# A change to a kernel

A Trainium2 kernel in raw Bass. Each change is traced through the code before it is run; then its result is given, and at the end why.

## The inputs

The reference program's inputs, by name, type and shape:

~~~text
x: float32 [4, 512, 512]
ctx_512: float32 [4, 512, 128]
L0_xattn_W0: float32 [8, 128, 64]
L0_xattn_a_self0: float32 [8, 64]
L0_xattn_a_neigh0: float32 [8, 64]
L0_xattn_b0: float32 [8, 64]
L0_xattn_W1: float32 [8, 512, 64]
L0_xattn_a_self1: float32 [8, 64]
L0_xattn_a_neigh1: float32 [8, 64]
L0_xattn_b1: float32 [8, 64]
L0_ffn_gate_w: float32 [8, 512]
L0_ffn_gate_proj: float32 [8, 352, 512]
L0_ffn_up_proj: float32 [8, 352, 512]
L0_ffn_down_proj: float32 [8, 512, 352]
L1_xattn_W_k: float32 [128, 128]
L1_xattn_b_k: float32 [128]
L1_xattn_ln_gamma: float32 [512]
L1_xattn_ln_beta: float32 [512]
L1_ffn_w_gate: float32 [512, 2048]
L1_ffn_w_up: float32 [512, 2048]
L1_ffn_w_down: float32 [2048, 512]
~~~

## The kernel

This version passes the check below. Parts that the changes do not touch are left out, as marked.

~~~python
from contextlib import ExitStack
from itertools import islice
import concourse.bass as bass
from concourse import mybir
F32 = mybir.dt.float32
F32R = mybir.dt.float32r
BF16 = mybir.dt.bfloat16
I32 = mybir.dt.int32
ALU = mybir.AluOpType
ACT = mybir.ActivationFunctionType
AX = mybir.AxisListType
P = 128
B, N, D = 4, 512, 512
T = B * N // P
TB = N // P
# ... lines 16 to 42 left out
        self.eng, self.sem, self.n = eng, sem, 0
# ... lines 44 to 51 left out
class Norm:
    def __init__(self, tag, sb, sem, X, ident, negh, banks, buffers=2):
        self.X, self.ident, self.negh, self.banks, self.nb = X, ident, negh, banks, buffers
        self.stats = sb(tag + "stats", [P, TB, 6], F32)
        self.mv = sb(tag + "mean_var", [P, T, 2], F32)
        self.ve = sb(tag + "var_eps", [P, T], F32)
# ... lines 58 to 60 left out
        self.var_ready = sem(tag + "var_ready")
# ... lines 62 to 66 left out
    def dve_stats(self, chain, c):
# ... lines 68 to 73 left out
        chain.eng.tensor_scalar(self.ve[:, TB * c:TB * c + TB], self.mv[:, TB * c:TB * c + TB, 1], EPS, None,
                                ALU.add).then_inc(self.var_ready, 1)
    def pool_rstd(self, eng, c):
        eng.wait_ge(self.var_ready, c + 1)
        s = slice(TB * c, TB * c + TB)
        eng.tensor_tensor(self.rstd[:, s], self.ve[:, s], self.negh[:, 0:TB], ALU.pow).then_inc(self.rstd_ready, 1)
    def dve_stats_for_act(self, chain, c):
# ... lines 81 to 87 left out
        chain.eng.tensor_scalar(self.nmean[:, s], self.mv[:, s, 0], -1.0, None, ALU.mult)
        chain.eng.tensor_scalar(self.ve[:, s], self.mv[:, s, 1], EPS, None, ALU.add).then_inc(self.var_ready, 1)
    def pool_rstd_for_act(self, eng, c):
        eng.wait_ge(self.var_ready, c + 1)
        s = slice(TB * c, TB * c + TB)
        eng.tensor_tensor(self.rstd[:, s], self.ve[:, s], self.negh[:, 0:TB], ALU.pow).then_inc(self.rstd_ready, 1)
        eng.wait_ge(self.rstd_ready, 2 * c + 1)
        eng.tensor_tensor(self.nmean[:, s], self.nmean[:, s], self.rstd[:, s], ALU.mult).then_inc(self.rstd_ready, 1)
    def act_norm(self, eng, t):
# ... lines 97 to 100 left out
        eng.activation(self.xn[:, t % self.nb, :], self.X[:, t, :], ACT.Identity, bias=self.nmean[:, t:t + 1],
                       scale=self.rstd[:, t:t + 1]).then_inc(self.xn_ready, 1)
    def dve_norm(self, eng, t):
# ... lines 104 to 107 left out
        eng.tensor_scalar(self.xn[:, t % self.nb, :], self.X[:, t, :], self.mv[:, t, 0:1], self.rstd[:, t:t + 1],
                          ALU.subtract, ALU.mult).then_inc(self.xn_ready, 1)
    def pe_turn(self, eng, t):
        k = len(self.banks)
        bank = self.banks[t % k]
        eng.wait_ge(self.xn_ready, t + 1)
        if t >= k:
            eng.wait_ge(self.lo_done, t - k + 1)
        for d in range(DC):
            ins = eng.transpose(bank[:, P * d:P * d + P], self.xn[:, t % self.nb, P * d:P * d + P], self.ident[:, :])
        ins.then_inc(self.turned, 1)
# ... lines 119 to 125 left out
def gat_one_hot(nc, outer, dram):
    X, ident, negh, flag = outer["X"], outer["ident"], outer["negh"], outer["flag"]
    with ExitStack() as ctx:
        def sb(name, shape, dt=F32):
            return ctx.enter_context(nc.sbuf_tensor("g_" + name, shape, dt))
# ... lines 131 to 146 left out
        ve = sb("var_eps", [P, T])
# ... lines 148 to 181 left out
        var_ready, rstd_ready = sem("ga_var_ready"), sem("ga_rstd_ready")
# ... lines 183 to 192 left out
        with nc.Block() as block:
# ... lines 194 to 209 left out
            def _(pool):
                pool.memset(ident[:, :], 0.0).then_inc(pool_const, 1)
                pool.memset(negh[:, :], -0.5).then_inc(pool_const, 1)
# ... lines 213 to 215 left out
                def rstd_of(b):
                    pool.wait_ge(var_ready, b + 1)
                    s = slice(TB * b, TB * b + TB)
                    pool.tensor_tensor(rstd[:, s], ve[:, s], negh[:, 0:TB], ALU.pow).then_inc(rstd_ready, 1)
# ... lines 220 to 315 left out
            def _(act):
# ... lines 317 to 333 left out
                def elu_parts(b, fc):
# ... lines 335 to 338 left out
                    act.activation(ebuf[:, j % 2, :], HBANK[j % 2], ACT.Exp, bias=b0_col[:, fc:fc + 1])
                    act.activation(rbuf[:, j % 2, :], HBANK[j % 2], ACT.Relu, bias=b0_col[:, fc:fc + 1]).then_inc(h_act, 1)
# ... lines 341 to 347 left out
                def z_exp_of(b, n):
                    t = TB * b + n
                    act.wait_ge(ring_free, 2 * TB * b + TB + n + 1)
                    act.activation(zexp[:, t % 2, :], zbuf[:, t % 2, :], ACT.Exp).then_inc(z_exp, 1)
# ... lines 352 to 373 left out
            def _(dve):
                chain = Chain(dve, dve_chain)
                dve.wait_ge(pool_const, 3)
                def norm_stats(b):
# ... lines 378 to 384 left out
                    dve.tensor_scalar(ve[:, TB * b:TB * b + TB], mv[:, TB * b:TB * b + TB, 1], EPS, None,
                                      ALU.add).then_inc(var_ready, 1)
                def one_hot(t):
# ... lines 388 to 392 left out
                    chain.link(dve.tensor_scalar(a, X[:, t, :], mv[:, t, 0:1], rstd[:, t:t + 1], ALU.subtract,
                                                 ALU.mult))
# ... lines 395 to 403 left out
                def bound_part(layer):
# ... lines 405 to 408 left out
                    for k in ([0] if layer == 0 else range(1, 1 + DC)):
                        ins = dve.tensor_tensor(w_raw[:, k, :], w_raw[:, k, :], att[:, 0, :], ALU.mult)
# ... lines 411 to 479 left out
                chain.link(dve.tensor_scalar(tops[:, :, :], top[:, :, 0:2], MASK, None, ALU.mult))
# ... lines 481 to 487 left out
                chain.link(dve.tensor_tensor(hw[:, :], hcol[:, :], wmax[:, 1:1 + DC], ALU.mult))
# ... lines 489 to 495 left out
                chain.link(dve.tensor_tensor(red[:, 4:5], red[:, 1:2], red[:, 2:3], ALU.mult))
                chain.link(dve.tensor_scalar(red[:, 5:7], red[:, 3:5], BOUND_MAX, None, ALU.is_le))
                chain.link(dve.tensor_tensor(red[:, 5:6], red[:, 5:6], red[:, 6:7], ALU.mult))
                chain.link(dve.tensor_tensor(red[:, 5:6], red[:, 5:6], red[:, 0:1], ALU.mult))
# ... lines 500 to 504 left out
        self.eng, self.sem, self.per, self.turn, self.n = eng, sem, per, turn, 0
# ... lines 506 to 511 left out
def gat_general(nc, outer, dram):
    X, ident, negh, ps = (outer[k] for k in ("X", "ident", "negh", "ps"))
    with ExitStack() as ctx:
        def sb(name, shape, dt=F32):
            return ctx.enter_context(nc.sbuf_tensor("gg_" + name, shape, dt))
# ... lines 517 to 524 left out
        bias = sb("bias", [P, 2, D])
# ... lines 526 to 541 left out
        nmax = sb("nmax", [P, 1])
# ... lines 543 to 546 left out
        head_const, var_ready, rstd_ready, chain0 = sem("head_const"), sem("var_ready"), sem("rstd_ready"), sem("chain0")
# ... lines 548 to 551 left out
        with nc.Block() as block:
            @block.sync
            def _(sp):
# ... lines 555 to 558 left out
                for layer in range(2):
# ... lines 560 to 562 left out
                    sp.dma_start(bias[:, layer, :], dram[f"b{layer}"].broadcast_to([P, D])).then_inc(ld, 16)
            @block.gpsimd
            def _(pool):
# ... lines 566 to 569 left out
                pool.wait_ge(var_ready, 1)
                for c in range(B):
                    s = slice(TB * c, TB * c + TB)
                    pool.tensor_tensor(rstd[:, s], rstd[:, s], negh[:, 0:TB], ALU.pow).then_inc(rstd_ready, 1)
# ... lines 574 to 611 left out
            def _(act):
                for layer in range(2):
                    q = L[layer]
                    with act.Fori(0, T) as t:
                        with act.Fori(0, H) as h:
                            n = t * H + h
                            act.wait_ge(q["sc_ready"], n + 1)
                            act.activation(al[:, :], sc[:, :], ACT.Exp, bias=nmax[:, 0:1],
                                           accum_out=den[:, 0:1]).then_inc(q["al_ready"], 1)
                        act.wait_ge(q["z_ready"], t + 1)
                        act.activation(ez[:, :], ez[:, :], ACT.Exp).then_inc(q["ez_ready"], 1)
            @block.vector
            def _(dve):
# ... lines 625 to 630 left out
                dve.tensor_scalar(rstd[:, :], mv[:, :, 1], EPS, None, ALU.add).then_inc(var_ready, 1)
                dve.wait_ge(rstd_ready, B)
                for layer in range(2):
                    q = L[layer]
                    src, chunks = (cT, 1) if layer == 0 else (hT, DC)
                    with dve.Fori(0, T) as t:
# ... lines 637 to 640 left out
                        lc.link(dve.tensor_tensor(tmp[:, :], ps[:, 0, :], att[:, layer, 0, :], ALU.mult))
                        lc.link(dve.tensor_reduce(s_self[:, bass.ds(t, 1), :], tmp[:, :].rearrange("p (h o) -> p h o", h=H),
                                                  AX.X, ALU.add))
                        lc.link(dve.tensor_tensor(tmp[:, :], ps[:, 0, :], att[:, layer, 1, :], ALU.mult))
                        lc.link(dve.tensor_reduce(s_neigh[:, :], tmp[:, :].rearrange("p (h o) -> p h o", h=H), AX.X,
                                                  ALU.add))
                        dve.sem_inc(q["neigh_ready"], 1)
# ... lines 648 to 650 left out
                    with dve.Fori(0, B) as b:
# ... lines 652 to 656 left out
                        with dve.Fori(0, TB) as i:
# ... lines 658 to 660 left out
                            lc.link(dve.tensor_scalar(mask[:, :], X[:, bass.ds(t, 1), :], mv[:, bass.ds(t, 1), 0],
                                                      rstd[:, bass.ds(t, 1)], ALU.subtract, ALU.mult))
                            lc.link(dve.tensor_scalar(mask[:, :], mask[:, :], -1.0, None, ALU.add))
                            dve.tensor_scalar(mask[:, :], mask[:, :], MASK, None, ALU.mult).then_inc(q["mask_ready"], 1)
                            lc.end()
                            with dve.Fori(0, H) as h:
# ... lines 667 to 671 left out
                                lc.link(dve.scalar_tensor_tensor(out=sc[:, :], in0=sc[:, :], scalar=SLOPE, in1=sc[:, :],
                                                                 op0=ALU.mult, op1=ALU.max))
                                lc.link(dve.tensor_tensor(sc[:, :], sc[:, :], mask[:, :], ALU.add))
                                dve.tensor_reduce(nmax[:, 0:1], sc[:, :], AX.X, ALU.max,
# ... lines 676 to 681 left out
                                lc.link(dve.tensor_scalar(z[:, bass.ds(h * FO, FO)], ps[:, 4, 0:FO], den[:, 0:1], None,
                                                          ALU.mult))
# ... lines 684 to 686 left out
                            lc.link(dve.tensor_tensor(z[:, :], z[:, :], bias[:, layer, :], ALU.add))
# ... lines 688 to 703 left out
class Units:
# ... lines 705 to 712 left out
        sem = outer["sem"]
# ... lines 714 to 794 left out
    def dve_hid(self, dve, u, c, r, sg, out):
        dve.wait_ge(self.silu, self.at(u, c, r) + 1)
        k = self.bank(c, r)
        dve.tensor_tensor(out, sg[:, k, :], self.UP[k], ALU.mult).then_inc(self.hid_made, 1)
    def dve_wait_acc(self, dve, u, c, i):
        dve.wait_ge(self.acc_done, 16 * u + (4 * c + i + 1))
def route(nc, outer, dram):
    X, ident, negh, ps, sem, rt = (outer[k] for k in ("X", "ident", "negh", "ps", "sem", "route"))
    J = 2 * T
    XN = 4
    with ExitStack() as ctx:
        def sb(name, shape, dt=F32):
            return ctx.enter_context(nc.sbuf_tensor("r_" + name, shape, dt))
# ... lines 808 to 846 left out
        norm = Norm("r_", sb, sem, X, ident, negh, [ps[:, 0, :], ps[:, 1, :]], XN)
# ... lines 848 to 854 left out
        with nc.Block() as block:
            @block.sync
            def _(sp):
                sp.dma_start(gw_raw[:, :, :], dram["gate_w"]).then_inc(ld_gw, 16)
                for t in range(T):
                    sp.wait_ge(norm.xn_ready, t + 1)
                    sp.dma_start(rt["xn_dram"][P * t:P * t + P, :], norm.xn[:, t % XN, :]).then_inc(xn_stored[t % XN], 16)
# ... lines 862 to 864 left out
            def _(pool):
# ... lines 866 to 875 left out
                for c in range(B):
                    norm.pool_rstd(pool, c)
# ... lines 878 to 884 left out
            def _(pe):
                for c in range(B):
                    for i in range(TB):
                        norm.pe_turn(pe, TB * c + i)
                    pe.wait_ge(norm.lo_done, TB * (c + 1))
# ... lines 890 to 912 left out
            def _(act):
                act.wait_ge(ld_gw, 16)
                act.copy(gw_hi[:, :, :], gw_raw[:, :, :]).then_inc(gw_hi_done, 1)
                for c in range(B):
                    for i in range(TB):
                        if i == 0 and c >= 1:
                            act.wait_ge(lg_done, c)
                        norm.act_hi(act, TB * c + i, x_hi[:, :, P * i:P * i + P])
# ... lines 921 to 928 left out
                act.activation(ex[:, :, :], lg[:, :, :], ACT.Exp).then_inc(exped, 1)
            @block.vector
            def _(dve):
# ... lines 932 to 938 left out
                norm.dve_stats(chain, 0)
                for c in range(B):
                    if c + 1 < B:
                        norm.dve_stats(chain, c + 1)
                    for i in range(TB + 1):
                        t = TB * c + i
                        if i < TB:
                            if t >= XN:
                                dve.wait_ge(xn_stored[t % XN], 16 * (t // XN))
                            norm.dve_norm(dve, t)
                        if i >= 1:
                            norm.dve_lo(dve, t - 1, x_hi[:, :, P * (i - 1):P * i], x_lo[:, :, P * (i - 1):P * i])
# ... lines 951 to 959 left out
                link(dve.tensor_tensor(eq[:, :, :, :], eq[:, :, :, :],
                                       before_e[:, :, :].unsqueeze(1).broadcast_to([P, T, E, E]), ALU.mult))
# ... lines 962 to 966 left out
                link(dve.tensor_tensor(ex[:, :, :], keep[:, :, :], ex[:, :, :], ALU.mult))
                link(dve.tensor_reduce(den[:, :], ex[:, :, :], AX.X, ALU.add))
                link(dve.reciprocal(den[:, :], den[:, :]))
                link(dve.tensor_tensor(tw[:, :, :], ex[:, :, :], per_e(den[:, :]), ALU.mult))
                link(dve.tensor_copy(iota_f[:, :], iota_i[:, :]))
                link(dve.tensor_copy(tok_f[:, :], tok_i[:, :]))
                link(dve.tensor_scalar(steps[:, :], iota_f[:, 0:T], float(P), None, ALU.mult))
# ... lines 974 to 995 left out
                link(dve.tensor_scalar(cumb[:, z, :], start[:, :], float(P), 1.0, ALU.mult, ALU.add))
                link(dve.tensor_tensor(pos[:, :, :], pos[:, :, :], cumb[:, z, :].unsqueeze(1).broadcast_to([P, T, E]),
                                       ALU.add))
                link(dve.tensor_tensor(high[:, :, :], keep[:, :, :], pos[:, :, :], ALU.mult))
                link(dve.tensor_scalar(high[:, :, :], high[:, :, :], -1.0, None, ALU.add))
                link(dve.tensor_scalar(low[:, :, :], keep[:, :, :], -BIG, BIG - 1.0, ALU.mult, ALU.add))
# ... lines 1002 to 1012 left out
                dve.tensor_tensor(blk_hot[:, :, :].rearrange("p (t k) b -> p t (k b)", k=2),
                                  blk_hot[:, :, :].rearrange("p (t k) b -> p t (k b)", k=2),
                                  tok_f[:, :].unsqueeze(2).broadcast_to([P, T, 2 * REAL]), ALU.mult).then_inc(hot, 1)
                link(dve.tensor_tensor(low[:, :, :], low[:, :, :], per_e(pos2[:, :, 0]), ALU.is_equal))
                link(dve.tensor_tensor(low[:, :, :], low[:, :, :], tw[:, :, :], ALU.mult))
                link(dve.tensor_reduce(rt["weight"][:, :, 0], low[:, :, :], AX.X, ALU.add))
                link(dve.tensor_tensor(high[:, :, :], high[:, :, :], per_e(pos2[:, :, 1]), ALU.is_equal))
                link(dve.tensor_tensor(high[:, :, :], high[:, :, :], tw[:, :, :], ALU.mult))
# ... lines 1021 to 1028 left out
                for row, bit in ((1, NEXT), (2, MORE)):
                    link(dve.scalar_tensor_tensor(out=tabf[:, 0, :], in0=tabf[:, row, :], scalar=float(bit),
                                                  in1=tabf[:, 0, :], op0=ALU.mult, op1=ALU.add))
# ... lines 1032 to 1035 left out
def moe(nc, outer, dram):
    X, ident, ps, sem, rt = (outer[k] for k in ("X", "ident", "ps", "sem", "route"))
    FP = RE * P
    with ExitStack() as ctx:
        def sb(name, shape, dt=F32):
            return ctx.enter_context(nc.sbuf_tensor("m_" + name, shape, dt))
# ... lines 1042 to 1082 left out
        with nc.Block() as block:
            @block.sync
            def _(sp):
# ... lines 1086 to 1099 left out
                for k in range(2):
                    sp.sem_inc(stored[k], 16)
# ... lines 1102 to 1106 left out
            def _(pool):
                def gather(g, b):
# ... lines 1109 to 1111 left out
                    pool.tensor_tensor(spacer[:, :], ident[:, 0:1], ident[:, 0:1], ALU.mult)
# ... lines 1113 to 1126 left out
                pool.sem_inc(dn_lo, 1)
# ... lines 1128 to 1187 left out
            def _(act):
# ... lines 1189 to 1214 left out
                    with act.If((entry & NEXT) != 0):
                        split(number(entry), other(entry), (2, 3))
                    result(g - 1, 1 - k, 2 * i + j // 2 + 1)
                act.sem_inc(y_done, 2)
                rows_hi(0, 0)
                act_silu(0, 0)
                rows_hi(1, 1)
                split(1, slice(1, 2), range(DC))
                pipeline(act, body)
                hidden_hi(REAL - 1, 0)
                result(REAL - 1, 0, (REAL - 1) // 2 + 1)
            @block.vector
            def _(dve):
                def rows_lo(g, k):
                    dve.wait_ge(x_hi_done, g + 1)
                    dve.tensor_tensor(xT_lo[:, k, :, :], XB.rearrange("p (d n) -> p d n", d=DC),
                                      xT_hi[:, k, :, :].bitcast(F32), ALU.subtract).then_inc(x_lo_done, 1)
                def hidden(g, k):
                    dve.wait_ge(silu, g + 1)
                    dve.wait_ge(up_done, g + 1)
                    dve.tensor_tensor(hid[:, k, 0:FE], sg[:, k, :], UP[k], ALU.mult).then_inc(hid_made, 1)
                def hidden_lo(g, k):
                    dve.wait_ge(h_hi_done, g + 1)
                    dve.tensor_tensor(hT_lo[:, k, :, :], HB.rearrange("p (r n) -> p r n", r=RE),
                                      hT_hi[:, k, :, :].bitcast(F32), ALU.subtract).then_inc(h_lo_done, 1)
                def split(e1, at):
                    for d in range(DC):
                        dve.wait_ge(gu_hi, DC * e1 + d + 1)
                        ins = dve.tensor_tensor(rt["gu_w_lo"][:, at, d], rt["raw_gu"][:, d].unsqueeze(1),
                                                rt["gu_w_hi"][:, at, d].bitcast(F32), ALU.subtract)
                    ins.then_inc(gu_lo, 1)
                def split_down(e1, at):
                    dve.wait_ge(ld_dn, 16 * RE * e1 + 16 * RE)
                    dve.tensor_copy(rt["dn_w_hi"][:, at], rt["raw_dn"].unsqueeze(1)).then_inc(dn_hi, 1)
                def body(g, j, i):
                    k = (j + 1) % 2
                    entry = table(dve, g)
                    hidden_lo(g - 1, 1 - k)
                    hidden(g, k)
                    if not is_last(g):
                        rows_lo(g + 1, 1 - k)
                    with dve.If((entry & NEXT) != 0):
                        split(number(entry), other(entry))
                        dve.wait_ge(down_done, g)
                        split_down(number(entry), other(entry))
                dve.memset(hid[:, :, :], 0.0).then_inc(hid_made, 2)
                dve.wait_ge(hid_made, 2)
                dve.sem_inc(gu_lo, 1)
                rows_lo(0, 0)
                hidden(0, 0)
                rows_lo(1, 1)
                split(1, slice(1, 2))
                split_down(1, slice(1, 2))
                pipeline(dve, body)
                hidden_lo(REAL - 1, 0)
def image_attention(nc, outer, dram):
    X, ident, negh, ps, sem, rt = (outer[k] for k in ("X", "ident", "negh", "ps", "sem", "route"))
    with ExitStack() as ctx:
        def sb(name, shape, dt=F32):
            return ctx.enter_context(nc.sbuf_tensor("a_" + name, shape, dt))
        pair = [sb(f"pair{k}", [P, D]) for k in range(2 * TB)]
        x_hi = sb("x_hi", [P, 2, DC, N], F32R)
        x_lo = sb("x_lo", [P, 2, DC, N], F32R)
        c_raw = sb("c_raw", [P, B * N])
        c_hi = sb("c_hi", [P, B * N], F32R)
        c_lo = sb("c_lo", [P, B * N], F32R)
        wk_raw = sb("wk_raw", [P, CTX])
        wk_hi = sb("wk_hi", [P, CTX], F32R)
        wk_lo = sb("wk_lo", [P, CTX], F32R)
        bk = sb("bk", [P, 1])
        gamma = sb("gamma", [P, N])
        beta = sb("beta", [P, N])
        kvT = sb("kvT", [P, N])
        kvT_hi = sb("kvT_hi", [P, B, N], F32R)
        kvT_lo = sb("kvT_lo", [P, B, N], F32R)
        kv_hi = sb("kv_hi", [P, B, TB, CTX], F32R)
        kv_lo = sb("kv_lo", [P, B, TB, CTX], F32R)
        o_hi = sb("o_hi", [P, N], F32R)
        o_lo = sb("o_lo", [P, N], F32R)
        st = sb("st", [P, 2, 6])
# ... lines 1295 to 1301 stand in the diff
        rden = sb("rden", [P, T])
        norm = Norm("a_", sb, sem, X, ident, negh, [ps[:, 0, :], ps[:, 1, :]])
        KVB, KTB, OB = ps[:, 2, :], ps[:, 3, :], ps[:, 4, :]
        SIM = [ps[:, 5, :], ps[:, 6, :], ps[:, 7, :]]
        ld_c, ld_wk, ld_row = sem("a_ld_c"), sem("a_ld_wk"), sem("a_ld_row")
        in_hi, in_lo = sem("a_in_hi"), sem("a_in_lo")
        kvT_done, kvT_made, kvT_hi_done, kvT_lo_done = (
            sem("a_" + n) for n in ("kvT_done", "kvT_made", "kvT_hi_done", "kvT_lo_done"))
        kv_turned, kv_hi_done, kv_lo_done = sem("a_kv_turned"), sem("a_kv_hi_done"), sem("a_kv_lo_done")
        o_done, o_hi_done, o_lo_done = sem("a_o_done"), sem("a_o_hi_done"), sem("a_o_lo_done")
        sim_done, sim_free = sem("a_sim_done"), sem("a_sim_free")
        var_ready, rs_ready, y_ready, prob_ready, x_added = (
            sem("a_" + n) for n in ("svar_ready", "srs_ready", "y_ready", "prob_ready", "x_added"))
        dve_chain = sem("a_dve_chain")
        paired = [sem(f"a_paired{k}") for k in range(2 * TB)]
        added, scaled, summed = sem("a_added"), sem("a_scaled"), sem("a_summed")
        with nc.Block() as block:
            @block.sync
            def _(sp):
                sp.dma_start(wk_raw[:, :], dram["wkT"]).then_inc(ld_wk, 16)
                sp.dma_start(bk[:, :], dram["bk"]).then_inc(ld_wk, 16)
                sp.dma_start(c_raw[:, :], dram["ctxT"]).then_inc(ld_c, 16)
                sp.dma_start(gamma[:, :], dram["gamma"].broadcast_to([P, N])).then_inc(ld_row, 16)
                sp.dma_start(beta[:, :], dram["beta"].broadcast_to([P, N])).then_inc(ld_row, 16)
                sp.wait_ge(summed, 2 * TB)
                for r in range(2):
                    sp.dma_start(outer["raw_gu"][:, r, :, :], dram["ffn_gu"][r]).then_inc(outer["ld_gu"][r], 16)
                for r in range(RQ):
                    sp.dma_start(outer["raw_dn"][:, r, :], dram["ffn_dn"][r]).then_inc(outer["ld_dn"][r], 16)
            @block.gpsimd
            def _(pool):
                def gather(c, i):
                    for k in range(2):
                        if c == 1:
                            pool.wait_ge(added, TB * k + i + 1)
                        if c >= 2:
                            pool.wait_ge(summed, 2 * TB * (c - 2) + 2 * i + k + 1)
                        j = 2 * (TB * c + i) + k
                        pool.indirect_dma_start(out=pair[2 * i + k][:, :], out_offset=None, in_=rt["y_dram"],
                                                in_offset=bass.IndirectOffsetOnAxis(ap=rt["slot"][:, j:j + 1], axis=0)
                                                ).then_inc(paired[2 * i + k], 16)
                def add_pair(c, i):
                    t, n = TB * c + i, 2 * (TB * (c - 1) + i)
                    for k in range(2):
                        pool.wait_ge(scaled, n + k + 1)
                        if k == 1:
                            pool.wait_ge(summed, n + 1)
                        pool.tensor_tensor(X[:, t, :], X[:, t, :], pair[2 * i + k][:, :], ALU.add).then_inc(summed, 1)
                for i in range(TB):
                    gather(0, i)
                norm.pool_rstd_for_act(pool, 0)
                for i in range(TB):
# ... lines 1354 to 1364 stand in the diff
                            gather(b + 2, i)
                            if i >= 1:
                                add_pair(b + 2, i - 1)
                    if b + 2 < B:
                        add_pair(b + 2, TB - 1)
            @block.tensor
            def _(pe):
                pe.wait_ge(in_lo, 2)
                for b in range(B):
                    if b >= 1:
                        pe.wait_ge(kvT_made, b)
                    product3(pe, KVB, wk_hi[:, :], wk_lo[:, :], c_hi[:, N * b:N * b + N], c_lo[:, N * b:N * b + N],
                             True, True).then_inc(kvT_done, 1)
                    pe.wait_ge(kvT_made, b + 1)
                    if b >= 1:
                        pe.wait_ge(kv_lo_done, b)
                    for i in range(TB):
                        ins = pe.transpose(KTB[:, P * i:P * i + P], kvT[:, P * i:P * i + P], ident[:, :])
                    ins.then_inc(kv_turned, 1)
                pe.wait_ge(kv_lo_done, B)
                for t in range(TB):
                    norm.pe_turn(pe, t)
                for b in range(B):
                    pe.wait_ge(norm.lo_done, TB * (b + 1))
                    if b >= 1:
                        pe.wait_ge(o_lo_done, b)
                    for j in range(TB):
                        ins = product3(pe, OB, kv_hi[:, b, j, :], kv_lo[:, b, j, :], x_hi[:, b % 2, j, :], x_lo[:, b % 2, j, :],
                                       j == 0, j == TB - 1)
                    ins.then_inc(o_done, 1)
                    pe.wait_ge(o_lo_done, b + 1)
                    for i in range(TB):
                        t = TB * b + i
                        if i == TB - 1 and b + 1 < B:
                            for n in range(TB * (b + 1), TB * (b + 2)):
                                norm.pe_turn(pe, n)
                        if t >= 3:
                            pe.wait_ge(sim_free, t - 2)
                        product3(pe, SIM[t % 3], o_hi[:, P * i:P * i + P], o_lo[:, P * i:P * i + P], kvT_hi[:, b, :],
                                 kvT_lo[:, b, :], True, True).then_inc(sim_done, 1)
            @block.scalar
            def _(act):
                act.wait_ge(ld_wk, 32)
                act.copy(wk_hi[:, :], wk_raw[:, :]).then_inc(in_hi, 1)
                act.wait_ge(ld_c, 16)
                act.copy(c_hi[:, :], c_raw[:, :]).then_inc(in_hi, 1)
                for b in range(B):
                    act.wait_ge(kvT_made, b + 1)
                    act.copy(kvT_hi[:, b, :], kvT[:, :]).then_inc(kvT_hi_done, 1)
                    act.wait_ge(kv_turned, b + 1)
                    act.copy(kv_hi[:, b, :, :], KTB.rearrange("p (j d) -> p j d", j=TB)).then_inc(kv_hi_done, 1)
                def x_norm(c, i):
                    norm.act_norm(act, TB * c + i)
                def x_hi_of(c, i):
                    if c >= 2 and i == 0:
                        act.wait_ge(o_done, c - 1)
                    norm.act_hi(act, TB * c + i, x_hi[:, c % 2, :, P * i:P * i + P])
                def scale_pair(c, i):
                    for k in range(2):
                        t, pk = TB * c + i, pair[2 * i + k]
                        act.wait_ge(paired[2 * i + k], 16 * (c + 1))
                        act.activation(pk[:, :], pk[:, :], ACT.Identity,
                                       scale=rt["weight"][:, t, k:k + 1]).then_inc(scaled, 1)
                def exp_of(t):
# ... lines 1429 to 1435 stand in the diff
                    x_norm(0, i + 1)
                    x_hi_of(0, i)
# ... lines 1438 to 1448 stand in the diff
                            x_norm(b + 1, i)
                            x_norm(b + 1, i + 1)
                            x_hi_of(b + 1, i)
# ... lines 1452 to 1457 stand in the diff
            def _(dve):
                chain = Chain(dve, dve_chain)
                def add_pairs(k):
                    for i in range(TB):
                        dve.wait_ge(paired[2 * i + k], 16)
                        if k == 1:
                            dve.wait_ge(added, i + 1)
                        dve.scalar_tensor_tensor(out=X[:, i, :], in0=pair[2 * i + k][:, :],
                                                 scalar=rt["weight"][:, i, k:k + 1], in1=X[:, i, :],
                                                 op0=ALU.mult, op1=ALU.add).then_inc(added, 1)
                    dve.wait_ge(added, TB * (k + 1))
                def x_lo_of(c, i):
                    s = slice(P * i, P * i + P)
                    norm.dve_lo(dve, TB * c + i, x_hi[:, c % 2, :, s], x_lo[:, c % 2, :, s])
                dve.wait_ge(in_hi, 2)
                dve.tensor_tensor(wk_lo[:, :], wk_raw[:, :], wk_hi[:, :].bitcast(F32), ALU.subtract).then_inc(in_lo, 1)
                dve.tensor_tensor(c_lo[:, :], c_raw[:, :], c_hi[:, :].bitcast(F32), ALU.subtract).then_inc(in_lo, 1)
                for b in range(B):
                    dve.wait_ge(kvT_done, b + 1)
                    if b >= 1:
                        dve.wait_ge(kv_turned, b)
                        dve.wait_ge(kvT_lo_done, b)
                    dve.tensor_scalar(kvT[:, :], KVB, bk[:, 0:1], None, ALU.add).then_inc(kvT_made, 1)
                    if b < 2:
                        add_pairs(b)
                    if b == 2:
                        norm.dve_stats_for_act(chain, 0)
                    dve.wait_ge(kvT_hi_done, b + 1)
                    dve.tensor_tensor(kvT_lo[:, b, :], kvT[:, :], kvT_hi[:, b, :].bitcast(F32),
                                      ALU.subtract).then_inc(kvT_lo_done, 1)
# ... lines 1488 to 1507 stand in the diff
                    dve.wait_ge(chain.sem, chain.n)
                    dve.tensor_reduce(nmax[:, t:t + 1], yt, AX.X, ALU.max, negate=True).then_inc(y_ready, 1)
                def add_prob(t):
                    dve.wait_ge(prob_ready, t + 1)
                    chain.link(dve.reciprocal(rden[:, t:t + 1], den[:, t:t + 1]))
                    dve.scalar_tensor_tensor(out=X[:, t, :], in0=prob[:, t % 2, :], scalar=rden[:, t:t + 1],
                                             in1=X[:, t, :], op0=ALU.mult, op1=ALU.add).then_inc(x_added, 1)
# ... lines 1515 to 1527 stand in the diff
                            if i == 0:
                                dve.wait_ge(summed, 2 * TB * (b + 1))
                                norm.dve_stats_for_act(chain, b + 1)
# ... lines 1531 to 1536 stand in the diff
    HN = N // 2
    with ExitStack() as ctx:
        def sb(name, shape, dt=F32):
            return ctx.enter_context(nc.sbuf_tensor("f_" + name, shape, dt))
        x_hi = sb("x_hi", [P, DC, B * N], F32R)
        x_lo = sb("x_lo", [P, DC, B * N], F32R)
        w_hi = sb("w_hi", [P, RQ, 3, D], F32R)
        w_lo = sb("w_lo", [P, RQ, 3, D], F32R)
        hid_hi = sb("hid_hi", [P, 1, RQ, N], F32R)
        hid_lo = sb("hid_lo", [P, 1, RQ, N], F32R)
        sg = sb("sg", [P, 2, N])
        hid = sb("hid", [P, RQ, N])
        mag = sb("mag", [P, RQ, N])
        beats = sb("beats", [P, 6, HN], BF16)
        tally = sb("tally", [P, RQ, HN], BF16)
        norm = Norm("f_", sb, sem, X, ident, negh, [ps[:, 4 + i, :] for i in range(TB)])
        mag_ready, mag_free, masked, dve_chain = sem("f_mag_ready"), sem("f_mag_free"), sem("f_masked"), sem("f_dve_chain")
        step_chain, stored = sem("f_step_chain"), sem("f_stored")
        u = Units("f_", outer, Q, RQ, 2, w_hi, w_lo, x_hi, x_lo, hid_hi, hid_lo, los=2)
        LINKS = 2 * 4
        with nc.Block() as block:
            @block.sync
            def _(sp):
                for r in range(2, RQ):
                    u.load_gate_up(sp, dram["ffn_gu"], 0, r)
                with sp.Fori(1, Q) as q:
                    for r in range(2):
                        u.load_gate_up(sp, dram["ffn_gu"], q, r)
                    for r in range(RQ):
                        u.load_down(sp, dram["ffn_dn"], q, r)
                    for r in range(2, RQ):
                        u.load_gate_up(sp, dram["ffn_gu"], q, r)
                for c in range(B):
                    sp.wait_ge(u.acc_free, TB + 16 * (Q - 1) + 4 * (c + 1))
                    sp.dma_start(out[c], X[:, TB * c:TB * c + TB, :]).then_inc(stored, 16)
                sp.wait_ge(stored, 16 * B)
            @block.gpsimd
            def _(pool):
                norm.pool_rstd(pool, 0)
                for r in range(RQ):
                    u.pool_gate_up(pool, 0, r)
                    if r + 1 < B:
                        norm.pool_rstd(pool, r + 1)
                for r in range(RQ):
                    u.pool_down(pool, 0, r)
                with pool.Fori(1, Q) as q:
                    for r in range(RQ):
                        u.pool_gate_up(pool, q, r)
                    for r in range(RQ):
                        u.pool_down(pool, q, r)
            @block.tensor
            def _(pe):
                for t in range(TB):
                    norm.pe_turn(pe, t)
                pe.wait_ge(norm.lo_done, TB)
                turns = iter(range(TB, T))
                def turn_two():
                    for t in islice(turns, 2):
                        norm.pe_turn(pe, t)
                u.pe_gate_up(pe, 0, 0, first=True, between=turn_two)
                pe.wait_ge(norm.lo_done, T)
                u.pe_rest(pe)
            @block.scalar
            def _(act):
                def x_hi_of(t):
                    norm.act_hi(act, t, x_hi[:, :, P * t:P * t + P])
                for r in range(2):
                    u.act_gate_up(act, 0, r, first=True)
                for t in range(TB):
                    x_hi_of(t)
                def sparsify(q, c, first=False):
                    s = 8 * q + 2 * c
                    act.wait_ge(u.hid_made, u.at(q, c, RQ))
                    for h in range(2):
                        half = slice(HN * h, HN * h + HN)
                        if not first:
                            act.wait_ge(mag_free, s + (h - 1))
                        act.activation(mag[:, :, half], hid[:, :, half], ACT.Abs).then_inc(mag_ready, 1)
                    if not first:
                        act.wait_ge(u.acc_done, 16 * q + 4 * c)
# ... lines 1617 to 1646 left out
            def _(dve):
                chain = Chain(dve, dve_chain)
                def x_lo_of(t):
                    s = slice(P * t, P * t + P)
                    norm.dve_lo(dve, t, x_hi[:, :, s], x_lo[:, :, s])
                def norm_chunk(c):
                    for i in range(0, TB, 2):
                        for t in (TB * c + i, TB * c + i + 1):
                            norm.dve_norm(dve, t)
                        if i == 0 and c + 1 < B:
                            norm.dve_stats(chain, c + 1)
                        for t in (TB * c + i, TB * c + i + 1):
                            x_lo_of(t)
                norm.dve_stats(chain, 0)
                norm_chunk(0)
                dve.sem_inc(u.acc_free, TB)
# ... lines 1663 to 1673 left out
                def keep_two(q, c, h):
# ... lines 1675 to 1684 left out
                    dve.sem_inc(mag_free, 1)
# ... lines 1686 to 1696 left out
                    for r, (bound, op) in enumerate(((1.5, ALU.is_ge), (-0.5, ALU.is_le), (0.5, ALU.is_le),
                                                     (1.5, ALU.is_le))):
                        ins = dve.scalar_tensor_tensor(out=hid[:, r, half], in0=tally[:, r, :], scalar=bound,
                                                       in1=hid[:, r, half], op0=op, op1=ALU.mult)
                    ins.then_inc(step_chain, 1)
                    dve.wait_ge(step_chain, links + 4)
                    dve.sem_inc(masked, 1)
# ... lines 1704 to 1722 left out
def build(nc, dram, out):
    with ExitStack() as ctx:
        def sem(name):
            return ctx.enter_context(nc.semaphore(name))
        def sb(name, shape, dt=F32):
            return ctx.enter_context(nc.sbuf_tensor(name, shape, dt))
        outer = {
            "sem": sem,
            "X": sb("x", [P, T, D]),
            "ident": sb("ident", [P, P]),
            "negh": sb("minus_half", [P, TB]),
            "flag": sb("flag", [1, 1], I32),
            "ps": ctx.enter_context(nc.psum_tensor("ps", [P, 8, 512], F32)),
# ... lines 1736 to 1812 left out
~~~

## The check

Each version is built for the chip and then run in the instruction-level simulator with its race detector on. The run must end, and the outputs must be finite and agree with the reference within bounds. A version can fail by a data race, a semaphore race, a deadlock, NaN or inf, wrong values, a read of memory that it has not written, or a refusal by the build. The simulator fills memory that was never written with NaN and refuses most reads of bytes that still belong to an earlier tile.

## Change 1, to the kernel above

~~~diff
--- before.py
+++ after.py
@@ -1295,7 +1295,7 @@
         mv = sb("mv", [P, T, 2])
         ve = sb("ve", [P, T])
         rs = sb("rs", [P, T])
-        y = sb("y", [P, 2, N])
+        y = sb("y", [P, 3, N])
         nmax = sb("nmax", [P, T])
         prob = sb("prob", [P, 2, N])
         den = sb("den", [P, T])
@@ -1354,11 +1354,14 @@
                     gather(1, i)
                 for i in range(TB):
                     add_pair(1, i)
+                def rs_of(t):
+                    pool.wait_ge(var_ready, t + 1)
+                    pool.tensor_tensor(rs[:, t:t + 1], ve[:, t:t + 1], negh[:, 0:1], ALU.pow).then_inc(rs_ready, 1)
+                rs_of(0)
                 for b in range(B):
                     for i in range(TB):
-                        t = TB * b + i
-                        pool.wait_ge(var_ready, t + 1)
-                        pool.tensor_tensor(rs[:, t:t + 1], ve[:, t:t + 1], negh[:, 0:1], ALU.pow).then_inc(rs_ready, 1)
+                        if TB * b + i + 1 < T:
+                            rs_of(TB * b + i + 1)
                         if i == 0 and b + 1 < B:
                             norm.pool_rstd_for_act(pool, b + 1)
                         if b + 2 < B:
@@ -1429,7 +1432,7 @@
                     act.wait_ge(y_ready, t + 1)
                     if t >= 2:
                         act.wait_ge(x_added, t - 1)
-                    act.activation(prob[:, t % 2, :], y[:, t % 2, :], ACT.Exp, bias=nmax[:, t:t + 1],
+                    act.activation(prob[:, t % 2, :], y[:, t % 3, :], ACT.Exp, bias=nmax[:, t:t + 1],
                                    accum_out=den[:, t:t + 1]).then_inc(prob_ready, 1)
                 for i in (0, 2):
                     x_norm(0, i)
@@ -1438,11 +1441,13 @@
                     x_hi_of(0, i + 1)
                 for i in range(TB):
                     scale_pair(1, i)
-                for b in range(B):
+                def o_hi_of(b):
                     act.wait_ge(o_done, b + 1)
                     if b >= 1:
                         act.wait_ge(sim_done, TB * b)
                     act.copy(o_hi[:, :], OB).then_inc(o_hi_done, 1)
+                o_hi_of(0)
+                for b in range(B):
                     for i in range(TB):
                         exp_of(TB * b + i)
                         if b + 1 < B and i % 2 == 0:
@@ -1452,6 +1457,8 @@
                             x_hi_of(b + 1, i + 1)
                         if b + 2 < B and i >= 1:
                             scale_pair(b + 2, i - 1)
+                    if b + 1 < B:
+                        o_hi_of(b + 1)
                     if b + 2 < B:
                         scale_pair(b + 2, TB - 1)
             @block.vector
@@ -1488,20 +1495,21 @@
                     dve.wait_ge(kv_hi_done, b + 1)
                     dve.tensor_tensor(kv_lo[:, b, :, :], KTB.rearrange("p (j d) -> p j d", j=TB),
                                       kv_hi[:, b, :, :].bitcast(F32), ALU.subtract).then_inc(kv_lo_done, 1)
-                def scores_norm(t):
-                    sim, yt = SIM[t % 3], y[:, t % 2, :]
+                def centre(t):
+                    sim, yt = SIM[t % 3], y[:, t % 3, :]
                     dve.wait_ge(sim_done, t + 1)
                     chain.link(dve.bn_stats(st[:, t % 2, :], sim))
                     chain.link(dve.bn_aggr(mv[:, t, :], st[:, t % 2, :]))
                     dve.tensor_scalar(ve[:, t:t + 1], mv[:, t, 1:2], EPS_ATT / SCALE ** 2, None,
                                       ALU.add).then_inc(var_ready, 1)
-                    if t >= 2:
-                        dve.wait_ge(prob_ready, t - 1)
-                    chain.n += 1
+                    if t >= 3:
+                        dve.wait_ge(prob_ready, t - 2)
                     dve.scalar_tensor_tensor(out=yt, in0=sim, scalar=mv[:, t, 0:1], in1=gamma[:, :], op0=ALU.subtract,
-                                             op1=ALU.mult).then_inc(chain.sem, 1)
+                                             op1=ALU.mult).then_inc(sim_free, 1)
+                def scores_norm(t):
+                    yt = y[:, t % 3, :]
                     dve.wait_ge(rs_ready, t + 1)
-                    dve.wait_ge(chain.sem, chain.n)
+                    dve.wait_ge(sim_free, t + 1)
                     chain.n += 1
                     dve.scalar_tensor_tensor(out=yt, in0=yt, scalar=rs[:, t:t + 1], in1=beta[:, :], op0=ALU.mult,
                                              op1=ALU.add).then_inc(chain.sem, 1)
@@ -1515,13 +1523,17 @@
                 dve.wait_ge(ld_row, 32)
                 for i in range(TB):
                     x_lo_of(0, i)
-                for b in range(B):
+                def o_lo_of(b):
                     dve.wait_ge(o_hi_done, b + 1)
                     dve.tensor_tensor(o_lo[:, :], OB, o_hi[:, :].bitcast(F32), ALU.subtract).then_inc(o_lo_done, 1)
+                o_lo_of(0)
+                centre(0)
+                for b in range(B):
                     for i in range(TB):
                         t = TB * b + i
+                        if i + 1 < TB:
+                            centre(t + 1)
                         scores_norm(t)
-                        dve.sem_inc(sim_free, 1)
                         if t >= 1:
                             add_prob(t - 1)
                         if b + 1 < B:
@@ -1531,6 +1543,9 @@
                             if i in (1, 2):
                                 x_lo_of(b + 1, 2 * i - 2)
                                 x_lo_of(b + 1, 2 * i - 1)
+                            if i == TB - 1:
+                                o_lo_of(b + 1)
+                                centre(t + 1)
                 add_prob(T - 1)
 def ffn(nc, outer, dram, out):
     X, ident, negh, ps, sem = (outer[k] for k in ("X", "ident", "negh", "ps", "sem"))
~~~

### Trace

**Step 1. The hunks in order.**
- Hunk 1: `y` grows from `[P, 2, N]` to `[P, 3, N]`, which adds 2048 bytes per partition.
- Hunk 2 (gpsimd): the rstd work on `ve`, `rs`, `var_ready` and `rs_ready` becomes `rs_of`. `rs_of(0)` runs ahead of the loop and `rs_of(t + 1)` runs in trip t.
- Hunk 3 (scalar): `exp_of` reads `y[:, t % 3, :]`.
- Hunk 4 (scalar): the copy of `OB` to `o_hi` becomes `o_hi_of`, with block 0 ahead of the loop.
- Hunk 5 (scalar): `o_hi_of(b + 1)` stands at the end of block b, before the last `scale_pair(b + 2, TB - 1)`.
- Hunk 6 (vector): `scores_norm` splits into `centre` (stats, `ve`, first product into `y`, increments `sim_free`) and `scores_norm` (second product, max).
- Hunk 7 (vector): `o_lo_of(0)` and `centre(0)` come first. In each trip `centre(t + 1)` precedes `scores_norm(t)` for i < 3, and the `sem_inc(sim_free, 1)` goes away.
- Hunk 8 (vector): at i == 3 with b + 1 < B, `o_lo_of(b + 1)` and `centre(t + 1)` follow.

Here T = 16, TB = 4 and B = 4.

**Step 2. Space for `y`.** Growth is 2 KiB per partition. The declarations of `raw_gu`, `raw_dn` and other outer tensors are left out, so the total cannot be formed.

**Step 3. Does the three-slot `y` keep a reader's data?** `centre(t)` writes slot t % 3 after `dve.wait_ge(prob_ready, t - 2)`, for t ≥ 3. At t = 3 that is `prob_ready` ≥ 1, so the exponential of t = 0, the last ACT reader of slot 0, has finished. At t = 15 the wait is 13, so exponential 12 has finished. The max reduction of t − 3 is covered too, because `exp_of` waits on the `y_ready` which that reduction increments. Closed by the `prob_ready` line.

**Step 4. Does `sim_free` now protect the SIM banks?** PE writes `SIM[t % 3]` after `pe.wait_ge(sim_free, t - 2)`. At t = 3 this is 1, met when the first product of `centre(0)` completes. That product is the last reader of bank `SIM[0]`. `scores_norm` no longer reads `sim`. The bn_stats read precedes it through the chain: the product needs `mv`, which bn_aggr writes, both under `chain.link`; the body of `link` is left out.

The in-place product in `scores_norm(t)` waits `sim_free` ≥ t + 1. By then `centre(t + 1)` may have been issued, so the count may run to t + 2. Both increments come from DVE, whose queue the Trainium skill's PSUM page calls strict FIFO, so value t + 1 belongs to `centre(t)`. The wait is on the semaphore attached to the writer, which covers this same-engine read-after-write.

**Step 5. Operands.** `centre` reads `sim` from PSUM and `gamma` from SBUF: one tensor input from PSUM, with the scalar a `[P, 1]` column, and output to fp32 SBUF. These are the operands of the old instruction. `rs_of` touches only SBUF, which GpSimd may access. Legal.

**Step 6. The new order: what does `centre(t + 1)` wait for?** It starts with `dve.wait_ge(sim_done, t + 1)` for its own index. So DVE in trip t, for i < 3, cannot reach `scores_norm(t)` until PE has finished the similarity product of t + 1. Trips of block 0:
- Before the loop: `centre(0)` waits `sim_done` ≥ 1.
- i = 0: `centre(1)` waits `sim_done` ≥ 2, then `scores_norm(0)`.
- i = 1: `centre(2)` waits `sim_done` ≥ 3, then `scores_norm(1)`, `add_prob(0)`, and `x_lo_of(1, 0)`, `x_lo_of(1, 1)`.
- i = 2: `centre(3)` waits `sim_done` ≥ 4, then `scores_norm(2)`.

The question is whether PE can produce product 3 before `scores_norm(2)` has run.

**Step 7. PE in block 0.** For i = 0, 1, 2 it issues products 0, 1, 2 with no `sim_free` wait, as t < 3. At i = 3 it first takes `if i == TB - 1 and b + 1 < B:` and runs `norm.pe_turn(pe, n)` for n = 4, 5, 6, 7. Only after those comes `product3(pe, SIM[t % 3], ...)` with the fourth `sim_done` increment. Each turn starts with `eng.wait_ge(self.xn_ready, t + 1)`: turn 4 wants 5, turn 5 wants 6, turn 6 wants 7, turn 7 wants 8. The turns also want `lo_done` ≥ 3, 4, 5, 6 with two banks. Block 0's four lo parts and `x_lo_of(1, 0)`, `x_lo_of(1, 1)` of trip i = 1 supply 6, so `lo_done` is not the blocker.

**Step 8. Who brings `xn_ready` to 7?** `act_norm` increments it once per tile. The prologue normalises tiles 0 to 3, giving 4. In the loop, ACT runs `exp_of(TB * b + i)` and, for even i, `x_norm(b + 1, i)` and `x_norm(b + 1, i + 1)`. At i = 0 tiles 4 and 5 bring the count to 6. Tiles 6 and 7 come only at i = 2, behind `exp_of(2)` on the same in-order queue. `exp_of(2)` opens with `act.wait_ge(y_ready, t + 1)`, that is `y_ready` ≥ 3.

**Step 9. Closing the circle.** The third `y_ready` increment is the max reduction of `scores_norm(2)`. On DVE that stands behind `centre(3)` in trip i = 2. So:
- DVE waits at `centre(3)` for `sim_done` ≥ 4.
- PE waits at `pe_turn(6)` for `xn_ready` ≥ 7, ahead of the fourth product.
- ACT waits at `exp_of(2)` for `y_ready` ≥ 3, ahead of `x_norm(1, 2)`.
- DVE has `scores_norm(2)` after the waiting `centre(3)`.

Could anything else supply one of these? `y_ready` is incremented only in `scores_norm`, the similarity `sim_done` only by that `product3`, and the block's `xn_ready` only by `act_norm`. The old order had no such edge: `scores_norm(2)` then wanted only `sim_done` ≥ 3, which PE issued before the turns. No timing breaks the circle, since all three positions are fixed in program order.

**Step 10. Remaining places, briefly.** Pool in trip i = 2 of block 0 executes `rs_of(3)`, waiting `var_ready` ≥ 4, which `centre(3)` would provide. It joins the stall and does not cause it. Earlier Pool trips close: `rs_of(1)` and `rs_of(2)` need `var_ready` 2 and 3 from `centre(1)` and `centre(2)`, both reached.

`o_hi_of(b + 1)` before the last `scale_pair` wants `o_done` and `sim_done` from PE and nothing from that `scale_pair`. It would not add a cycle of its own in block 0, since pairs of block b + 2 feed later stats, but it is never reached.

`o_lo_of(0)` then `centre(0)` on DVE follows PE's order: `o_lo_done` ≥ 1 precedes product 0. That start is sound.

**Step 11. Weighing.** The accesses before the stall are covered by steps 3 and 4. The four-wait circle at t = 2 and 3 of the first block is certain on every schedule. The forecast is a hang: DVE at `centre(3)`, PE at `pe_turn(6)` and ACT at `exp_of(2)`. A space refusal cannot be excluded from the printed lines, but 2 KiB makes it much less likely.

Verdict before the run: it deadlocks (chance of passing: 3 in 100).

### Result

The version deadlocked.

~~~text
DeadlockException: Deadlock detected!
simulate(): machine quiescent with 10 timeline(s) still parked — deadlock:
  Core 0: PE waits for ACT, ACT waits for DVE, DVE waits for PE.
  The program has branches, so an instruction said to be still to come may never run.
  Core 0: PE is stuck at I-6240 (EventSemaphore, just before kernel.py:117): a_xn_ready (Sem158) is 6 and must be >= 7. ACT I-6472 (Activation, kernel.py:101) would add 1, but comes 2 instructions after I-6469, where ACT is stuck; 9 more instructions would add to it.
  Core 0: ACT is stuck at I-6469 (EventSemaphore, just before kernel.py:1435): a_y_ready (Sem181) is 2 and must be >= 3. DVE I-6735 (TensorReduce, kernel.py:1517) would add 1, but comes 6 instructions after I-6724, where DVE is stuck; 13 more instructions would add to it.
  Core 0: DVE is stuck at I-6724 (BNStats, kernel.py:1501): a_sim_done (Sem177) is 3 and must be >= 4. PE I-6254 (Matmult, kernel.py:51) would add 1, but comes 12 instructions after I-6240, where PE is stuck; 12 more instructions would add to it.
  Core 0: PL is stuck at I-6024 (TensorTensor, kernel.py:1359): a_svar_ready (Sem179) is 3 and must be >= 4. DVE I-6728
~~~

## Trying a fix

Step 9 found this circle. PE holds at a_xn_ready 6 of 7, in `pe_turn(6)`; ACT at a_y_ready 2 of 3, in `exp_of(2)`; DVE at a_sim_done 3 of 4, in `centre(3)`. The repair issues the fourth product before the four turns, keeping the look-ahead in every trip.

~~~diff
--- before.py
+++ after.py
@@ -1399,11 +1399,11 @@
                     for i in range(TB):
                         t = TB * b + i
-                        if i == TB - 1 and b + 1 < B:
-                            for n in range(TB * (b + 1), TB * (b + 2)):
-                                norm.pe_turn(pe, n)
                         if t >= 3:
                             pe.wait_ge(sim_free, t - 2)
                         product3(pe, SIM[t % 3], o_hi[:, P * i:P * i + P], o_lo[:, P * i:P * i + P], kvT_hi[:, b, :],
                                  kvT_lo[:, b, :], True, True).then_inc(sim_done, 1)
+                        if i == TB - 1 and b + 1 < B:
+                            for n in range(TB * (b + 1), TB * (b + 2)):
+                                norm.pe_turn(pe, n)
             @block.scalar
             def _(act):
~~~

Product 3 now needs only `sim_free` ≥ 1, given by `centre(0)`; `centre(3)`, `scores_norm(2)`, `exp_of(2)` and turn 6 can then follow. In block 1, product 7 needs `sim_free` ≥ 5, given by `centre(4)` before that block. The turns use banks 0 and 1, apart from SIM, and no count changes. The remaining risks are left-out waits of `act_norm`, `act_hi` and `dve_lo`, and an unseen race over `sim_free`. A pass is likely. Chance of passing: 90 in 100.

The patched version passed the check.

The run confirms that the patched version ends with right values and no reported race (it was not run on a chip). The patch cures the fault; it gives up running the four turns ahead of a block's last product. The try's "keeping the look-ahead in every trip" is too wide: only trips with i < 3 run `centre(t + 1)` before `scores_norm(t)`, as `if i + 1 < TB:` shows. At i = 3 it runs after `scores_norm(t)`, and in the last block not at all.

## Why change 1 failed

The rule comes from the code and the message: no engine passes its own wait. Before the change `scores_norm(2)` needed `sim_done` no higher than 3, so all four turns could precede product 3. A chip run (not run) would hang too, since every instruction that would meet one of the three waits stands behind another of them; the Trainium skill's page on hangs lists unsatisfiable waits as a usual cause.

The trace in hindsight. The forecast was right, for the true cause. Steps 6 to 9 decided it and hold; step 10's Pool wait for `var_ready` 4 is in the message as well. Step 11's "four-wait circle" has three waits; the fourth line of step 9 is DVE's program order. Step 2's open doubt about space is settled, since the program was built and ran to the stall. Step 4 rested on the left-out body of `link`; the patched version keeps those lines, so the simulator accepts them. Step 10's view that `o_hi_of(b + 1)` adds no cycle in block 0 also stood on reasoning, and the pass with those lines kept agrees with it.

To carry over. When a software pipeline moves the wait for item t + 1 ahead of the work on item t on one engine, list what the producer of t + 1 must first get from the other queues. Check that none of it stands behind the work on t.
